# A change to a kernel

A Trainium2 kernel in raw Bass for eight cores. Each change is traced through the code before it is run; then its result is given, and at the end why.

## The inputs

From the reference program:

~~~python
kernel_name = 'mk_conv_preact_d1_conv_nhwc64_936563'
_drawn_inputs = setup_inputs
def setup_inputs(seed: int = 0):
    np.random.seed(seed)
    _w = jnp.asarray
    def _rec_inputs():
        import jax
        import jax.numpy as jnp
        _gk = jax.random.key(seed)
        x = -1.504e-05 + 0.9999 * jax.random.normal(jax.random.fold_in(_gk, 1), (1024, 64, 14, 64), jnp.float32)
        return x
    x = _rec_inputs()
    def _L0_conv_setup():
        import jax, jax.numpy as jnp
        import numpy as np
        EMB = 64
        SEQ = 14
        C = 64
        B = 1024
        LN_EPS = 1e-05
        key = jax.random.key(seed)
        ks = jax.random.split(key, 8)
        s = 1.0 / np.sqrt(EMB)
        return {'x': jax.random.normal(ks[0], (B, C, SEQ, EMB), dtype=jnp.float32), 'w_c': jax.random.normal(ks[1], (SEQ, SEQ), dtype=jnp.float32) * (1.0 / np.sqrt(SEQ)), 'Wq': jax.random.normal(ks[2], (EMB, EMB), dtype=jnp.float32) * s, 'bq': jax.random.normal(ks[3], (EMB,), dtype=jnp.float32) * 0.01, 'Wk': jax.random.normal(ks[4], (EMB, EMB), dtype=jnp.float32) * s, 'bk': jax.random.normal(ks[5], (EMB,), dtype=jnp.float32) * 0.01, 'Wv': jax.random.normal(ks[6], (EMB, EMB), dtype=jnp.float32) * s, 'bv': jax.random.normal(ks[7], (EMB,), dtype=jnp.float32) * 0.01, 'ln_g': jnp.ones((SEQ,), dtype=jnp.float32), 'ln_b': jnp.zeros((SEQ,), dtype=jnp.float32)}
    _L0_conv_all = _L0_conv_setup()
    _L0_conv_in = {k: v for k, v in _L0_conv_all.items() if k in ('w_c', 'Wq', 'bq', 'Wk', 'bk', 'Wv', 'bv', 'ln_g', 'ln_b', )}
    del _L0_conv_all
    return {
        "x": x,
        "L0_conv_w_c": _L0_conv_in["w_c"],
        "L0_conv_Wq": _L0_conv_in["Wq"],
        "L0_conv_bq": _L0_conv_in["bq"],
        "L0_conv_Wk": _L0_conv_in["Wk"],
        "L0_conv_bk": _L0_conv_in["bk"],
        "L0_conv_Wv": _L0_conv_in["Wv"],
        "L0_conv_bv": _L0_conv_in["bv"],
        "L0_conv_ln_g": _L0_conv_in["ln_g"],
        "L0_conv_ln_b": _L0_conv_in["ln_b"],
    }
def setup_inputs(seed=0):
    import zlib
    import numpy as np
    out = dict(_drawn_inputs(seed))
    spreads = {'L0_conv_ln_g': (1.0, 0.6), 'L0_conv_ln_b': (0.0, 2.0)}
    factors = {'L0_conv_bq': 57.636, 'L0_conv_bk': 64.0, 'L0_conv_bv': 5.651}
    for name, (base, spread) in spreads.items():
        noise = np.random.default_rng([zlib.crc32(name.encode()), seed]).standard_normal(out[name].shape)
        drawn = base * np.exp(spread * noise) if base else spread * noise
        out[name] = jnp.asarray(drawn.astype(out[name].dtype))
    for name, factor in factors.items():
        out[name] = (out[name] * factor).astype(out[name].dtype)
    return out
~~~

## The kernel

This version passes the check below.

~~~python
from contextlib import ExitStack
import numpy as np
import concourse.bass as bass
from concourse import mybir
F32 = mybir.dt.float32
ALU = mybir.AluOpType
ACT = mybir.ActivationFunctionType
AX_X = mybir.AxisListType.X
CORES = 8
P = 128
QUAD = 32
PAIR = 2
SETS = 2
SIDES = 2
UNIT = 2
SIDE_BLOCKS = 8
FOUR = 64
OWN, OTHER = 0, 1
X_SLOTS = 16
XS_SLOTS = 4
W_SLOTS = 4
RES_SLOTS = 4
B_SLOTS = 16
BD_SLOTS = 2
Z_LAG = 7
O_LAG = 8
STATS_LEAD = 5
GN_PAIRS = 2
GN_GROUP = 2
GN_EPS = 1e-5
LN_EPS = 1e-5
def conv_preact_kernel(nc, x_t, x_rows, consts, out_t, SEQ, EMB):
    NP, _, COLS = x_t.shape
    ROWS = PAIR * SEQ
    DATA = 2 * ROWS
    GROUPS = COLS // DATA
    HALF = GROUPS // 2 * DATA
    N = GROUPS
    BLOCKS = SIDE_BLOCKS
    NB = UNIT * N
    NU = NP // UNIT
    SCALE = float(EMB) ** -0.5
    assert NP % UNIT == 0 and NP % GN_PAIRS == 0 and UNIT == GN_PAIRS and GROUPS == 2 * BLOCKS
    TALL = QUAD * (SETS - 1) + ROWS
    assert SETS * EMB == P and ROWS <= QUAD and DATA <= FOUR and HALF <= 448 and UNIT * N * SEQ <= 448
    with ExitStack() as ctx:
        def sb(name, shape, dt=F32):
            return ctx.enter_context(nc.sbuf_tensor(name, shape, dt))
        def psum(name, shape):
            return ctx.enter_context(nc.psum_tensor(name, shape, F32))
        def sem(name):
            return ctx.enter_context(nc.semaphore(name))
        layout, width = const_layout(SEQ, EMB, NB)
        const = sb("const", [P, width])
        part = {name: const[0:rows, at:at + n] for name, (at, rows, n) in layout.items()}
        aw = sb("aw", [P, 2, EMB])
        a_bd = sb("a_bd", [P, P])
        w_col = sb("w_col", [P, 1])
        g_all = sb("g_all", [P, NB, SEQ])
        b_all = sb("b_all", [P, NB, SEQ])
        half_all = part["half"].rearrange("p (n s) -> p n s", s=PAIR)
        minus_half = sb("minus_half", [P, 2, GN_PAIRS])
        three = sb("three", [P, NB])
        ln_eps = sb("ln_eps", [P, 1])
        xt = sb("xt", [P, X_SLOTS, COLS])
        res = sb("res", [P, RES_SLOTS, 2 * HALF])
        xs = sb("xs", [P, XS_SLOTS, SETS, BLOCKS, EMB])
        a_wts = sb("a_wts", [P, W_SLOTS, EMB])
        v_wts = sb("v_wts", [P, W_SLOTS, EMB])
        zt = sb("zt", [P, 2, 2, HALF])
        hbd = sb("hbd", [P, 2, 2 * GROUPS, SETS, QUAD])
        stats = sb("stats", [P, 2, SIDES, 6])
        moments = sb("moments", [P, 2, GN_PAIRS, 2])
        gnsq = sb("gnsq", [P, 2, GN_PAIRS])
        gvar = sb("gvar", [P, 2, GN_PAIRS])
        gve = sb("gve", [P, 2, GN_PAIRS])
        gneg = sb("gneg", [P, 2, B_SLOTS])
        gscale = sb("gscale", [P, 2, B_SLOTS])
        gshift = sb("gshift", [P, B_SLOTS])
        h_bias = sb("h_bias", [P, B_SLOTS])
        o_bias = sb("o_bias", [P, B_SLOTS])
        en = sb("en", [P, 2, 2, UNIT, BLOCKS, PAIR, SEQ])
        esum = sb("esum", [P, NB])
        cent = sb("cent", [P, NB, SEQ])
        cg = sb("cg", [P, NB, SEQ])
        sq = sb("sq", [P, NB, SEQ])
        ssum = sb("ssum", [P, NB])
        lve = sb("lve", [P, NB])
        lln = sb("lln", [P, NB])
        lrs0 = sb("lrs0", [P, NB])
        nw = [sb(f"nw{n}", [P, NB]) for n in range(3)]
        lrs = sb("lrs", [P, NB])
        t1 = sb("t1", [P, NB, SEQ])
        t2 = sb("t2", [P, NB, SEQ])
        tmax = sb("tmax", [P, NB])
        t3 = sb("t3", [P, NB, SEQ])
        ex = sb("ex", [P, NB, SEQ])
        den = sb("den", [P, NB])
        rden = sb("rden", [P, NB])
        rden_s = sb("rden_s", [P, NB, PAIR])
        att = sb("att", [P, NB, QUAD])
        att_t = sb("att_t", [P, 2, 2, UNIT, BLOCKS, QUAD])
        att_bd = sb("att_bd", [P, BD_SLOTS, SETS, 2, UNIT, BLOCKS, QUAD])
        ps_h = psum("ps_h", [P, SIDES, 512])
        ps_z = psum("ps_z", [P, 2, 512])
        ps_e = psum("ps_e", [P, 512])
        ps_m = psum("ps_m", [P, 512])
        ps_o = psum("ps_o", [P, 2, 512])
        mixed = ps_m[:, 0:NB * SEQ].rearrange("p (n k) -> p n k", k=SEQ)
        at_small = NB * SEQ
        at_bias = at_small + 4 * GN_PAIRS
        group_moments = ps_m[:, at_small:at_bias].rearrange("p (o n t) -> p o n t", o=2, t=2)
        h_sums = ps_m[:, at_bias:at_bias + GN_PAIRS]
        o_sums = ps_m[:, at_bias + GN_PAIRS:at_bias + 2 * GN_PAIRS]
        const_loaded = sem("const_loaded")
        cleared = sem("cleared")
        scaled = sem("scaled")
        weights_mm = sem("weights_mm")
        weights_done = sem("weights_done")
        xt_loaded = [sem(f"xt_loaded{k}") for k in range(X_SLOTS)]
        stored = [sem(f"stored{k}") for k in range(RES_SLOTS)]
        att_moved = [sem(f"att_moved{k}") for k in range(BD_SLOTS)]
        bn_ready = sem("bn_ready")
        aggr_ready = sem("aggr_ready")
        square_ready = sem("square_ready")
        xs_loaded = [sem(f"xs_loaded{k}") for k in range(XS_SLOTS)]
        gm_mm = sem("gm_mm")
        gneg_ready = sem("gneg_ready")
        gnsq_ready = sem("gnsq_ready")
        gvar_ready = sem("gvar_ready")
        gve_ready = sem("gve_ready")
        gscale_ready = sem("gscale_ready")
        gshift_ready = sem("gshift_ready")
        a_wts_ready = sem("a_wts_ready")
        v_wts_ready = sem("v_wts_ready")
        bias_mm = sem("bias_mm")
        h_bias_ready = sem("h_bias_ready")
        o_bias_ready = sem("o_bias_ready")
        h_mm = sem("h_mm")
        z_mm = sem("z_mm")
        zt_ready = sem("zt_ready")
        hbd_ready = sem("hbd_ready")
        e_mm = sem("e_mm")
        en_ready = sem("en_ready")
        mix_mm = sem("mix_mm")
        esum_ready = sem("esum_ready")
        cent_ready = sem("cent_ready")
        cg_ready = sem("cg_ready")
        sq_ready = sem("sq_ready")
        ssum_ready = sem("ssum_ready")
        lve_ready = sem("lve_ready")
        lln_ready = sem("lln_ready")
        lrs0_ready = sem("lrs0_ready")
        nw_ready = sem("nw_ready")
        lrs_ready = sem("lrs_ready")
        t1_ready = sem("t1_ready")
        t2_ready = sem("t2_ready")
        tmax_ready = sem("tmax_ready")
        t3_ready = sem("t3_ready")
        ex_ready = sem("ex_ready")
        den_ready = sem("den_ready")
        rden_ready = sem("rden_ready")
        rdens_ready = sem("rdens_ready")
        att_ready = sem("att_ready")
        att_t_ready = sem("att_t_ready")
        o_mm = sem("o_mm")
        res_ready = sem("res_ready")
        DMA = 16
        CLEARED = 9
        WEIGHTS = 3 + SETS
        MOVES = 2 * SETS * 2
        block = ctx.enter_context(nc.Block())
        def after(eng, semaphore, value):
            if value > 0:
                eng.wait_ge(semaphore, value)
        def has(q):
            return 0 <= q < NP
        def unit(u):
            return 0 <= u < NU
        def fills(q, slots=X_SLOTS):
            return (q // slots + 1) * DMA
        def moves(u):
            return (u // BD_SLOTS + 1) * MOVES * DMA
        def groups(q):
            return q // GN_PAIRS + 1
        def columns(q, at=0, n=COLS):
            return xt[:, q % X_SLOTS, at:at + n]
        def batch(b):
            return slice(EMB * b, EMB * b + EMB)
        def other(b):
            return batch(SETS - 1 - b)
        STEPS = range(-STATS_LEAD, NP + O_LAG)
        @block.sync
        def _(sp):
            def load(q):
                sp.dma_start(columns(q), x_t[q]).then_inc(xt_loaded[q % X_SLOTS], DMA)
            def load_rows(q):
                k = q % XS_SLOTS
                after(sp, z_mm, q - XS_SLOTS + 1)
                for c in range(2):
                    sp.dma_start(xs[FOUR * c:FOUR * c + DATA, k].rearrange("p b i e -> p (b i e)"),
                                 x_rows[q, c]).then_inc(xs_loaded[k], DMA)
            def store(q):
                k = q % RES_SLOTS
                sp.wait_ge(res_ready, 2 * (q + 1))
                sp.dma_start(out_t[q], res[:, k]).then_inc(stored[k], DMA)
            def move_attention(u):
                k = u % BD_SLOTS
                sp.wait_ge(att_t_ready, u + 1)
                after(sp, z_mm, UNIT * (u - BD_SLOTS + 1))
                for c in range(2):
                    for b in range(SETS):
                        for j in range(2):
                            rows, to = FOUR * c + QUAD * b, FOUR * c + ROWS * j
                            sp.dma_start(att_bd[to:to + ROWS, k, b, j].rearrange("p u i w -> p (u i w)"),
                                         att_t[rows:rows + ROWS, u % 2, j].rearrange("p u i w -> p (u i w)")
                                         ).then_inc(att_moved[k], DMA)
            for q in range(X_SLOTS):
                load(q)
            for q in range(XS_SLOTS - 1):
                load_rows(q)
            for q in STEPS:
                o, u = q - O_LAG, (q - STATS_LEAD) // UNIT
                if q - Z_LAG + XS_SLOTS - 1 >= XS_SLOTS - 1 and has(q - Z_LAG + XS_SLOTS - 1):
                    load_rows(q - Z_LAG + XS_SLOTS - 1)
                if has(o):
                    store(o)
                    if has(o + X_SLOTS):
                        load(o + X_SLOTS)
                if q % UNIT == 1 and unit(u):
                    move_attention(u)
            for k in range(RES_SLOTS):
                sp.wait_ge(stored[k], len(range(k, NP, RES_SLOTS)) * DMA)
        @block.gpsimd
        def _(pool):
            nc.gpsimd.memset(minus_half[:], -0.5).then_inc(cleared, 1)
            nc.gpsimd.memset(three[:], 3.0).then_inc(cleared, 1)
            nc.gpsimd.memset(ln_eps[:], LN_EPS).then_inc(cleared, 1)
            nc.gpsimd.memset(att[:], 0.0).then_inc(cleared, 1)
            nc.gpsimd.memset(a_bd[:], 0.0).then_inc(cleared, 1)
            nc.gpsimd.memset(att_bd[:], 0.0).then_inc(cleared, 1)
            pool.wait_ge(cleared, CLEARED)
            def scaled_norm_weights():
                pool.wait_ge(const_loaded, DMA)
                nc.gpsimd.tensor_scalar(g_all[:], part["ln_g"].unsqueeze(1).to_broadcast([P, NB, SEQ]), SCALE / 2,
                                        None, ALU.mult).then_inc(scaled, 1)
                nc.gpsimd.tensor_scalar(b_all[:], part["ln_b"].unsqueeze(1).to_broadcast([P, NB, SEQ]), SCALE,
                                        None, ALU.mult).then_inc(scaled, 1)
                pool.wait_ge(scaled, 2)
            def group_scale(q):
                k = q % B_SLOTS
                pool.wait_ge(gvar_ready, groups(q))
                after(pool, gscale_ready, groups(q - GN_PAIRS))
                nc.gpsimd.tensor_scalar(gve[:], gvar[:], 0.0, GN_EPS, ALU.max, ALU.add).then_inc(gve_ready, 1)
                pool.wait_ge(gve_ready, groups(q))
                after(pool, o_bias_ready, groups(q - B_SLOTS))
                after(pool, v_wts_ready, q - B_SLOTS + GN_PAIRS)
                nc.gpsimd.tensor_tensor(gscale[:, :, k:k + GN_PAIRS], gve[:], minus_half[:],
                                        ALU.pow).then_inc(gscale_ready, 1)
                pool.wait_ge(gscale_ready, groups(q))
                nc.gpsimd.tensor_tensor(gshift[:, k:k + GN_PAIRS], gneg[:, OWN, k:k + GN_PAIRS],
                                        gscale[:, OWN, k:k + GN_PAIRS], ALU.mult).then_inc(gshift_ready, 1)
            def softmax_shift(u):
                pool.wait_ge(tmax_ready, u + 1)
                after(pool, ex_ready, u)
                nc.gpsimd.tensor_tensor(t3[:], t2[:], tmax[:].unsqueeze(2).to_broadcast([P, NB, SEQ]),
                                        ALU.subtract).then_inc(t3_ready, 1)
            def centred_times_weight(u):
                pool.wait_ge(cent_ready, u + 1)
                after(pool, t1_ready, u)
                nc.gpsimd.tensor_tensor(cg[:], cent[:], g_all[:], ALU.mult).then_inc(cg_ready, 1)
            def normalise_attention(u):
                pool.wait_ge(rden_ready, u + 1)
                nc.gpsimd.tensor_tensor(rden_s[:], rden[:].unsqueeze(2).to_broadcast([P, NB, PAIR]), half_all,
                                        ALU.mult).then_inc(rdens_ready, 1)
                pool.wait_ge(rdens_ready, u + 1)
                after(pool, att_t_ready, u)
                nc.gpsimd.tensor_tensor(
                    att[:, :, 0:ROWS].rearrange("p n (s k) -> p n s k", s=PAIR),
                    ex[:].unsqueeze(2).to_broadcast([P, NB, PAIR, SEQ]),
                    rden_s[:].unsqueeze(3).to_broadcast([P, NB, PAIR, SEQ]),
                    ALU.mult).then_inc(att_ready, 1)
            def layer_norm(u):
                pool.wait_ge(lrs0_ready, u + 1)
                pool.wait_ge(lve_ready, u + 1)
                nc.gpsimd.tensor_tensor(nw[0][:], lrs0[:], lrs0[:], ALU.mult).then_inc(nw_ready, 1)
                pool.wait_ge(nw_ready, 3 * u + 1)
                nc.gpsimd.tensor_tensor(nw[1][:], nw[0][:], lve[:], ALU.mult).then_inc(nw_ready, 1)
                pool.wait_ge(nw_ready, 3 * u + 2)
                nc.gpsimd.tensor_tensor(nw[2][:], three[:], nw[1][:], ALU.subtract).then_inc(nw_ready, 1)
                pool.wait_ge(nw_ready, 3 * u + 3)
                nc.gpsimd.tensor_tensor(lrs[:], nw[2][:], lrs0[:], ALU.mult).then_inc(lrs_ready, 1)
                pool.wait_ge(cg_ready, u + 1)
                pool.wait_ge(lrs_ready, u + 1)
                nc.gpsimd.tensor_tensor(t1[:], cg[:], lrs[:].unsqueeze(2).to_broadcast([P, NB, SEQ]),
                                        ALU.mult).then_inc(t1_ready, 1)
                pool.wait_ge(t1_ready, u + 1)
                after(pool, t3_ready, u)
                nc.gpsimd.tensor_tensor(t2[:], t1[:], b_all[:], ALU.add).then_inc(t2_ready, 1)
            for q in STEPS:
                u = q // UNIT - 1
                if q == -1:
                    scaled_norm_weights()
                if q % UNIT == 0:
                    if has(q + 2):
                        group_scale(q + 2)
                    if unit(u - 1):
                        softmax_shift(u - 1)
                    if unit(u):
                        centred_times_weight(u)
                else:
                    if unit(u - 1):
                        normalise_attention(u - 1)
                    if unit(u):
                        layer_norm(u)
        @block.scalar
        def _(act):
            act.dma_start(const[:], consts).then_inc(const_loaded, DMA)
            nc.scalar.preload_act_table_set("natural_log_exp_and_others")
            act.wait_ge(cleared, CLEARED)
            def energies_out(q):
                act.wait_ge(e_mm, q + 1)
                after(act, mix_mm, (q // UNIT - 2) + 1)
                nc.scalar.activation(en[:, q // UNIT % 2, :, q % UNIT].rearrange("p j i s k -> p j i (s k)"),
                                     ps_e[:, 0:HALF].rearrange("p (j i w) -> p j i w", j=2, w=ROWS),
                                     ACT.Copy).then_inc(en_ready, 1)
            def h_out(q):
                k = q % B_SLOTS
                act.wait_ge(h_mm, SETS * (q + 1))
                act.wait_ge(h_bias_ready, groups(q))
                after(act, e_mm, q - 1)
                for b in range(SETS):
                    nc.scalar.activation(
                        hbd[batch(b), q % 2, :, b, 0:ROWS].rearrange("p (y h) w -> p y h w", y=SIDES),
                        ps_h[batch(b), :, 0:HALF].rearrange("p y (h w) -> p y h w", w=ROWS),
                        ACT.Identity, bias=h_bias[batch(b), k:k + 1],
                        scale=gscale[batch(b), OWN, k:k + 1]).then_inc(hbd_ready, 1)
            def z_out(q):
                act.wait_ge(z_mm, q + 1)
                after(act, o_mm, SETS * (q - 1))
                nc.scalar.activation(zt[:, q % 2], ps_z[:, :, 0:HALF], ACT.Copy).then_inc(zt_ready, 1)
            def scaled_a(q):
                k = q % B_SLOTS
                act.wait_ge(gscale_ready, groups(q))
                if q == 0:
                    act.wait_ge(weights_done, WEIGHTS)
                after(act, h_mm, SETS * (q - W_SLOTS + 1))
                nc.scalar.activation(a_wts[:, q % W_SLOTS], aw[:, 0], ACT.Copy,
                                     scale=gscale[:, OWN, k:k + 1]).then_inc(a_wts_ready, 1)
            def scaled_v(q):
                k = q % B_SLOTS
                after(act, o_mm, SETS * (q - W_SLOTS + 1))
                nc.scalar.activation(v_wts[:, q % W_SLOTS], aw[:, 1], ACT.Copy,
                                     scale=gscale[:, OTHER, k:k + 1]).then_inc(v_wts_ready, 1)
            def mean_square(q):
                act.wait_ge(aggr_ready, q + 1)
                m, n = q // GN_PAIRS % 2, q % GN_PAIRS
                nc.scalar.activation(moments[:, m, n, 1:2], moments[:, m, n, 0:1], ACT.Identity,
                                     bias=moments[:, m, n, 1:2],
                                     scale=moments[:, m, n, 0:1]).then_inc(square_ready, 1)
            def squares(u):
                act.wait_ge(cent_ready, u + 1)
                after(act, ssum_ready, u)
                nc.scalar.activation(sq[:], cent[:], ACT.Square).then_inc(sq_ready, 1)
            def exponential(u):
                act.wait_ge(t3_ready, u + 1)
                after(act, att_ready, u)
                nc.scalar.activation(ex[:], t3[:], ACT.Exp).then_inc(ex_ready, 1)
            def first_rsqrt(u):
                act.wait_ge(ssum_ready, u + 1)
                nc.scalar.activation(lln[:], ssum[:], ACT.Ln, bias=ln_eps[:, 0:1],
                                     scale=1.0 / SEQ).then_inc(lln_ready, 1)
                after(act, nw_ready, 3 * u)
                nc.scalar.activation(lve[:], ssum[:], ACT.Identity, bias=ln_eps[:, 0:1],
                                     scale=1.0 / SEQ).then_inc(lve_ready, 1)
                act.wait_ge(lln_ready, u + 1)
                after(act, lrs_ready, u)
                nc.scalar.activation(lrs0[:], lln[:], ACT.Exp, scale=-0.5).then_inc(lrs0_ready, 1)
            for q in STEPS:
                u = q // UNIT - 1
                if has(q - 1):
                    energies_out(q - 1)
                if q % UNIT == 1 and unit(u):
                    first_rsqrt(u)
                if has(q - Z_LAG):
                    z_out(q - Z_LAG)
                if q % UNIT == 0 and unit(u - 1):
                    exponential(u - 1)
                if has(q + 2):
                    scaled_a(q + 2)
                if has(q - Z_LAG):
                    scaled_v(q - Z_LAG)
                if q % UNIT == 0 and unit(u):
                    squares(u)
                if has(q + 1):
                    h_out(q + 1)
                if has(q + STATS_LEAD):
                    mean_square(q + STATS_LEAD)
        @block.vector
        def _(dve):
            nc.vector.memset(hbd[:], 0.0).then_inc(cleared, 1)
            nc.vector.memset(ps_m[:], 0.0).then_inc(cleared, 1)
            nc.vector.memset(ps_e[:], 0.0).then_inc(cleared, 1)
            def statistics(q, j):
                k = q % X_SLOTS
                if j == 0:
                    dve.wait_ge(xt_loaded[k], fills(q))
                    after(dve, aggr_ready, q - 1)
                nc.vector.bn_stats(stats[:, q % 2, j], columns(q, HALF * j, HALF)).then_inc(bn_ready, 1)
            def channel_variance(q):
                dve.wait_ge(bn_ready, SIDES * (q + 1))
                after(dve, gm_mm, groups(q - 2 * GN_PAIRS))
                nc.vector.bn_aggr(moments[:, q // GN_PAIRS % 2, q % GN_PAIRS],
                                  stats[:, q % 2].rearrange("p j t -> p (j t)")).then_inc(aggr_ready, 1)
            def group_negated(q):
                k = q % B_SLOTS
                dve.wait_ge(gm_mm, groups(q))
                after(dve, gshift_ready, groups(q - B_SLOTS))
                nc.vector.tensor_scalar(gneg[:, :, k:k + GN_PAIRS], group_moments[:, :, :, 0], -1.0, None,
                                        ALU.mult).then_inc(gneg_ready, 1)
            def group_square(q):
                k = q % B_SLOTS
                dve.wait_ge(gneg_ready, groups(q))
                nc.vector.tensor_tensor(gnsq[:], group_moments[:, :, :, 0], gneg[:, :, k:k + GN_PAIRS],
                                        ALU.mult).then_inc(gnsq_ready, 1)
            def group_variance(q):
                dve.wait_ge(gnsq_ready, groups(q))
                after(dve, gve_ready, groups(q - GN_PAIRS))
                nc.vector.tensor_tensor(gvar[:], group_moments[:, :, :, 1], gnsq[:], ALU.add).then_inc(gvar_ready, 1)
            def biases(q):
                k = q % B_SLOTS
                dve.wait_ge(bias_mm, groups(q))
                if unit(q // UNIT - 2):
                    dve.wait_ge(mix_mm, q // UNIT - 1)
                dve.wait_ge(gscale_ready, groups(q))
                after(dve, hbd_ready, SETS * (q - B_SLOTS + GN_PAIRS))
                after(dve, res_ready, 2 * (q - B_SLOTS + GN_PAIRS))
                nc.vector.scalar_tensor_tensor(out=h_bias[:, k:k + GN_PAIRS], in0=h_sums, scalar=w_col[:, 0:1],
                                               in1=gscale[:, OWN, k:k + GN_PAIRS], op0=ALU.add,
                                               op1=ALU.mult).then_inc(h_bias_ready, 1)
                nc.vector.tensor_scalar(o_bias[:, k:k + GN_PAIRS], o_sums, part["bv"], None,
                                        ALU.add).then_inc(o_bias_ready, 1)
            def row_sums(u):
                dve.wait_ge(mix_mm, u + 1)
                nc.vector.reduce_sum(esum[:], mixed, AX_X).then_inc(esum_ready, 1)
            def centre(u):
                dve.wait_ge(esum_ready, u + 1)
                after(dve, cg_ready, u)
                after(dve, sq_ready, u)
                nc.vector.scalar_tensor_tensor(
                    out=cent[:], in0=esum[:].unsqueeze(2).to_broadcast([P, NB, SEQ]), scalar=-1.0 / SEQ,
                    in1=mixed, op0=ALU.mult, op1=ALU.add).then_inc(cent_ready, 1)
            def square_sums(u):
                dve.wait_ge(sq_ready, u + 1)
                after(dve, lrs0_ready, u)
                nc.vector.reduce_sum(ssum[:], sq[:], AX_X).then_inc(ssum_ready, 1)
            def maxima(u):
                dve.wait_ge(t2_ready, u + 1)
                nc.vector.reduce_max(tmax[:], t2[:], AX_X).then_inc(tmax_ready, 1)
            def denominators(u):
                dve.wait_ge(ex_ready, u + 1)
                nc.vector.reduce_sum(den[:], ex[:], AX_X).then_inc(den_ready, 1)
            def reciprocals(u):
                dve.wait_ge(den_ready, u + 1)
                after(dve, rdens_ready, u)
                nc.vector.reciprocal(rden[:], den[:]).then_inc(rden_ready, 1)
            def transpose_attention(u):
                dve.wait_ge(att_ready, u + 1)
                if unit(u - 2):
                    dve.wait_ge(att_moved[u % BD_SLOTS], moves(u - 2))
                nc.vector.transpose(att_t[:, u % 2].rearrange("p j u i c -> p (j u i c)"),
                                    att[:].rearrange("p n c -> p (n c)")).then_inc(att_t_ready, 1)
            def result(q):
                k = q % B_SLOTS
                dve.wait_ge(o_mm, SETS * (q + 1))
                after(dve, stored[q % RES_SLOTS], fills(q - RES_SLOTS, RES_SLOTS))
                for c in range(2):
                    nc.vector.scalar_tensor_tensor(
                        out=res[:, q % RES_SLOTS].rearrange("p (i c w) -> p i c w", c=2, w=DATA)[:, :, c],
                        in0=ps_o[:, c, 0:HALF].rearrange("p (i w) -> p i w", w=DATA), scalar=o_bias[:, k:k + 1],
                        in1=columns(q).rearrange("p (i c w) -> p i c w", c=2, w=DATA)[:, :, c],
                        op0=ALU.add, op1=ALU.add).then_inc(res_ready, 1)
            def product_of_weights():
                dve.wait_ge(const_loaded, DMA)
                dve.wait_ge(cleared, CLEARED)
                nc.vector.tensor_copy(aw[:, 1], part["wv"]).then_inc(weights_done, 1)
                dve.wait_ge(weights_mm, 2 * SETS)
                nc.vector.tensor_copy(aw[:, 0], ps_h[:, 0, 0:EMB]).then_inc(weights_done, 1)
                for b in range(SETS):
                    nc.vector.tensor_copy(a_bd[batch(b), batch(b)], ps_h[batch(b), 0, 0:EMB]).then_inc(weights_done, 1)
                nc.vector.tensor_copy(w_col[:], ps_h[:, 0, EMB:EMB + 1]).then_inc(weights_done, 1)
            for q in STEPS:
                u = q // UNIT - 1
                s = q + STATS_LEAD
                even = q % UNIT == 0
                if q == -4:
                    product_of_weights()
                if even and unit(u - 1):
                    maxima(u - 1)
                if not even and unit(u - 1):
                    denominators(u - 1)
                if has(s):
                    statistics(s, 0)
                if not even and unit(u - 1):
                    reciprocals(u - 1)
                if has(q - O_LAG) and has(s):
                    result(q - O_LAG)
                if has(s):
                    statistics(s, 1)
                if even:
                    if unit(u):
                        row_sums(u)
                    if has(s):
                        channel_variance(s)
                    if unit(u):
                        centre(u)
                    if has(q + 2):
                        biases(q + 2)
                    if unit(u):
                        square_sums(u)
                    if has(q - O_LAG) and not has(s):
                        result(q - O_LAG)
                else:
                    if has(q + 3):
                        group_negated(q + 3)
                    if has(s):
                        channel_variance(s)
                    if has(q + 3):
                        group_square(q + 3)
                    if unit(u - 1):
                        transpose_attention(u - 1)
                    if has(q + 3):
                        group_variance(q + 3)
                    if has(q - O_LAG) and not has(s):
                        result(q - O_LAG)
        @block.tensor
        def _(pe):
            pe.wait_ge(const_loaded, DMA)
            for b in range(SETS):
                nc.tensor.matmul(ps_h[batch(b), 0, 0:EMB], part["wq"], part["wk"],
                                 start=True, stop=True).then_inc(weights_mm, 1)
                nc.tensor.matmul(ps_h[batch(b), 0, EMB:EMB + 1], part["wk"], part["bq"],
                                 start=True, stop=True).then_inc(weights_mm, 1)
            pe.wait_ge(weights_done, WEIGHTS)
            pe.wait_ge(cleared, CLEARED)
            def attended(q):
                u = q // UNIT
                pe.wait_ge(att_moved[u % BD_SLOTS], moves(u))
                pe.wait_ge(xs_loaded[q % XS_SLOTS], 2 * fills(q, XS_SLOTS))
                after(pe, zt_ready, q)
                for i in range(BLOCKS):
                    for c in range(2):
                        for b in range(SETS):
                            rows = slice(FOUR * c, FOUR * c + DATA)
                            z = nc.tensor.matmul(ps_z[other(b), c, i * DATA:(i + 1) * DATA],
                                                 xs[rows, q % XS_SLOTS, b, i],
                                                 att_bd[rows, u % BD_SLOTS, b, :, q % UNIT, i, 0:ROWS],
                                                 start=True, stop=True)
                z.then_inc(z_mm, 1)
            def group_means(q):
                m = q // GN_PAIRS % 2
                pe.wait_ge(square_ready, q + GN_PAIRS)
                after(pe, gvar_ready, groups(q - GN_PAIRS))
                after(pe, o_bias_ready, groups(q - GN_PAIRS))
                after(pe, cent_ready, q // UNIT - 2)
                nc.tensor.matmul(group_moments[:, OWN], part["group"], moments[:, m], start=True, stop=True)
                nc.tensor.matmul(group_moments[:, OTHER], part["group_other"], moments[:, m], start=True,
                                 stop=True).then_inc(gm_mm, 1)
            def bias_products(q):
                k = q % B_SLOTS
                pe.wait_ge(gshift_ready, groups(q))
                nc.tensor.matmul(h_sums, a_bd[:], gshift[:, k:k + GN_PAIRS], start=True, stop=True)
                nc.tensor.matmul(o_sums, part["wv_bd"], gshift[:, k:k + GN_PAIRS], start=True,
                                 stop=True).then_inc(bias_mm, 1)
            def mixing(u):
                pe.wait_ge(en_ready, UNIT * (u + 1))
                after(pe, cent_ready, u)
                for s in range(PAIR):
                    m = nc.tensor.matmul(mixed, part[f"mix{s}"],
                                         en[:, u % 2, :, :, :, s].rearrange("p j u i k -> p (j u i) k"),
                                         start=s == 0, stop=s == PAIR - 1)
                m.then_inc(mix_mm, 1)
            def wait_for_h(q):
                pe.wait_ge(a_wts_ready, q + 1)
                pe.wait_ge(xt_loaded[q % X_SLOTS], fills(q))
                after(pe, hbd_ready, SETS * q)
            def wait_for_outputs(q):
                pe.wait_ge(v_wts_ready, q + 1)
                pe.wait_ge(zt_ready, q + 1)
                after(pe, res_ready, 2 * q)
            def h_columns(q, b, j):
                h = nc.tensor.matmul(ps_h[batch(b), j, 0:HALF], a_wts[batch(b), q % W_SLOTS],
                                     columns(q, HALF * j, HALF)[batch(b)], start=True, stop=True)
                if j == SIDES - 1:
                    h.then_inc(h_mm, 1)
            def outputs(q, b, c):
                o = nc.tensor.matmul(ps_o[batch(b), c, 0:HALF], v_wts[other(b), q % W_SLOTS],
                                     zt[other(b), q % 2, c], start=True, stop=True)
                if c == 1:
                    o.then_inc(o_mm, 1)
            def energies(q):
                pe.wait_ge(hbd_ready, SETS * (q + 1))
                after(pe, en_ready, q)
                for j in range(2):
                    for i in range(BLOCKS):
                        for c in range(2):
                            g, m = 2 * i + c, BLOCKS * j + i
                            e = nc.tensor.matmul(ps_e[FOUR * c:FOUR * c + TALL, m * ROWS:(m + 1) * ROWS],
                                                 hbd[:, q % 2, 2 * g + j].rearrange("p b w -> p (b w)")[:, 0:TALL],
                                                 columns(q, g * DATA + j * ROWS, ROWS), start=True, stop=True)
                e.then_inc(e_mm, 1)
            for q in STEPS:
                u = q // UNIT - 1
                if has(q - Z_LAG):
                    attended(q - Z_LAG)
                if has(q + 1):
                    wait_for_h(q + 1)
                if has(q - O_LAG):
                    wait_for_outputs(q - O_LAG)
                for j in range(SIDES):
                    for b in range(SETS):
                        if has(q + 1):
                            h_columns(q + 1, b, j)
                        if has(q - O_LAG):
                            outputs(q - O_LAG, b, j)
                if q % UNIT == 1 and has(q + 3):
                    group_means(q + 3)
                if q % UNIT == 0 and has(q + 2):
                    bias_products(q + 2)
                if q % UNIT == 0 and unit(u):
                    mixing(u)
                if has(q):
                    energies(q)
def const_layout(seq, emb, nb):
    widths = {"group": (P, P), "group_other": (P, P), "mix0": (P, P), "mix1": (P, P), "wv": (P, emb), "wv_bd": (P, P), "wq": (emb, emb),
              "wk": (emb, emb),
              "bq": (emb, 1), "bv": (P, 1), "ln_g": (P, seq), "ln_b": (P, seq), "half": (P, nb * PAIR)}
    at, layout = 0, {}
    for name, (rows, n) in widths.items():
        layout[name] = (at, rows, n)
        at += n
    return layout, at
def packed(w_c, Wq, bq, Wk, bk, Wv, bv, ln_g, ln_b, nb):
    seq, emb = w_c.shape[0], Wq.shape[0]
    layout, width = const_layout(seq, emb, nb)
    const = np.zeros((P, width), np.float32)
    def put(name, a):
        at, rows, n = layout[name]
        const[0:rows, at:at + n] = a
    row = np.arange(P)
    group = np.where(row[:, None] // GN_GROUP == row[None, :] // GN_GROUP, np.float32(1 / GN_GROUP), 0)
    put("group", group)
    put("group_other", np.roll(group, emb, 1))
    for s in range(PAIR):
        mix = np.zeros((P, P), np.float32)
        for r in range(P // QUAD):
            at = slice(QUAD * r + seq * s, QUAD * r + seq * (s + 1))
            mix[at, at] = w_c.T
        put(f"mix{s}", mix)
    put("wv", np.tile(Wv.T, (SETS, 1)))
    wv_bd = np.zeros((P, P), np.float32)
    for b in range(SETS):
        wv_bd[emb * b:emb * (b + 1), emb * b:emb * (b + 1)] = Wv.T
    put("wv_bd", wv_bd)
    put("wq", Wq)
    put("wk", Wk)
    put("bq", bq[:, None])
    put("bv", np.tile(bv, SETS)[:, None])
    put("ln_g", ln_g[None, :])
    put("ln_b", ln_b[None, :])
    half = np.stack([(row % QUAD) // seq == s for s in range(PAIR)], 1).astype(np.float32)
    put("half", np.tile(half, nb))
    return const
def kernel(x, L0_conv_w_c, L0_conv_Wq, L0_conv_bq, L0_conv_Wk, L0_conv_bk, L0_conv_Wv, L0_conv_bv,
           L0_conv_ln_g, L0_conv_ln_b):
    import concourse.bacc as bacc
    from concourse.bass_utils import run_bass_kernel_spmd
    B, C, SEQ, EMB = x.shape
    share = B // CORES
    pairs, slots = share // SETS, C // (SIDES * PAIR)
    data = 2 * PAIR * SEQ
    x = np.asarray(x).reshape(CORES, pairs, SETS, C, SEQ, EMB)
    consts = packed(*(np.asarray(a) for a in (
        L0_conv_w_c, L0_conv_Wq, L0_conv_bq, L0_conv_Wk, L0_conv_bk, L0_conv_Wv, L0_conv_bv,
        L0_conv_ln_g, L0_conv_ln_b)), UNIT * slots)
    cores = []
    for c in range(CORES):
        turned = x[c].transpose(0, 1, 4, 2, 3).reshape(pairs, SETS * EMB, C * SEQ)
        rows = x[c].reshape(pairs, SETS, SIDE_BLOCKS, 2, data, EMB).transpose(0, 3, 4, 1, 2, 5)
        cores.append({"in_x_t": np.ascontiguousarray(turned),
                      "in_x_rows": np.ascontiguousarray(rows).reshape(pairs, 2, data, -1), "in_consts": consts})
    nc = bacc.Bacc("TRN2", target_bir_lowering=False, num_devices=CORES)
    args = [nc.dram_tensor(name, a.shape, mybir.dt.from_np(a.dtype), kind="ExternalInput").ap()
            for name, a in cores[0].items()]
    args.append(nc.dram_tensor("out_t", (pairs, P, C * SEQ), F32, kind="ExternalOutput").ap())
    conv_preact_kernel(nc, *args, SEQ, EMB)
    r = run_bass_kernel_spmd(nc, cores, core_ids=list(range(CORES)))
    out = np.stack([r.results[c]["out_t"] for c in range(CORES)])
    return np.ascontiguousarray(
        out.reshape(CORES, pairs, SETS, EMB, C, SEQ).transpose(0, 1, 2, 4, 5, 3)).reshape(B, C, SEQ, EMB)
~~~

## The check

Each version is built for the chip and then run in the instruction-level simulator with its race detector on. The run must end, and the outputs must be finite and agree with the reference within bounds. A version can fail by a data race, a semaphore race, a deadlock, NaN or inf, wrong values, a read of memory that it has not written, or a refusal by the build. The simulator fills memory that was never written with NaN and refuses most reads of bytes that still belong to an earlier tile.

## Change 1, to the kernel above

~~~diff
--- before.py
+++ after.py
@@ -16,14 +16,14 @@
 SIDE_BLOCKS = 8
 FOUR = 64
 OWN, OTHER = 0, 1
-X_SLOTS = 16
+X_SLOTS = 18
 XS_SLOTS = 4
 W_SLOTS = 4
 RES_SLOTS = 4
 B_SLOTS = 16
-BD_SLOTS = 2
-Z_LAG = 7
-O_LAG = 8
+BD_SLOTS = 3
+Z_LAG = 8
+O_LAG = 9
 STATS_LEAD = 5
 GN_PAIRS = 2
 GN_GROUP = 2
@@ -467,7 +467,7 @@
             def transpose_attention(u):
                 dve.wait_ge(att_ready, u + 1)
                 if unit(u - 2):
-                    dve.wait_ge(att_moved[u % BD_SLOTS], moves(u - 2))
+                    dve.wait_ge(att_moved[(u - 2) % BD_SLOTS], moves(u - 2))
                 nc.vector.transpose(att_t[:, u % 2].rearrange("p j u i c -> p (j u i c)"),
                                     att[:].rearrange("p n c -> p (n c)")).then_inc(att_t_ready, 1)
             def result(q):
~~~

### Trace

1. The hunks, in order.
 - `X_SLOTS = 18`: `xt` slots, `xt_loaded` semaphores, `fills(q)`, `columns(q)`, and the SP line `load(o + X_SLOTS)`.
 - `BD_SLOTS = 3`: `att_bd` slots, `att_moved` semaphores, `moves(u)`, and the wait in `move_attention`.
 - `Z_LAG = 8`, `O_LAG = 9`: the steps of `attended`, `z_out`, `scaled_v`, `load_rows`, `outputs`, `result` and `store`, and the end of `STEPS`.
 - `transpose_attention` waits on `att_moved[(u - 2) % BD_SLOTS]`.

2. Sizes: NP=64, COLS=896, HALF=448, ROWS=28, NB=32, NU=32. Does SBUF hold the growth? In floats per partition, `xt` is 18·896=16128, `att_bd` 3·2048=6144, `res` 3584, `xs` 4096, `hbd` 4096, `zt` and `en` 1792 each, `att_t` 2048, `att` 1024, `const` 926, and the rest about 5440. That is about 47070 floats, 184 KiB. The Trainium skill's SBUF page gives about 208 KiB usable, so it fits. Three more semaphores leave the total near 85, under the 256 on the core, of which some are reserved.

3. Ring `xt`. SP at step q runs `store(q-9)` and then `load(q+9)` into the same slot, since (q-9)%18 = (q+9)%18. Can an old reader remain? `store` waits `res_ready` ≥ 2(o+1). `result(o)` needed `o_mm`, and PE issues `energies(o)` at step o, well before `outputs(o)` at o+9; the tensor engine page says matmuls complete in program order. The DVE's statistics precede too. The first reload is `load(18)` at q=9; `statistics(18)` is at q=13 and waits `fills(18)`=32. The last is `load(63)` at q=54, with statistics at q=58. Closed.

4. Ring `att_bd`. `move_attention(u)` is at SP step 2u+5; `attended(2u)` and `attended(2u+1)` are at PE steps 2u+8 and 2u+9.
 - u=0,1,2 go at q=5,7,9 to slots 0,1,2, with z thresholds ≤ 0.
 - u=3 at q=11 takes slot 0 and waits `z_mm` ≥ 2(3-3+1)=2, so pairs 0 and 1 have finished reading it. PE reaches pair 1 at step 9, so SP is not blocked by its own later work.
 - u=31 at q=67 takes slot 1 and waits `z_mm` ≥ 58; pair 57 is at PE step 65.
 The zero blocks of slot 2 come from `memset(att_bd[:], 0.0)`, which covers all slots; Pool waits `cleared` before the work that leads to `att_t_ready`. Closed.

5. Does `moves` count one use? Each move issues 2·2·2=8 DMAs, so 128 per use. u=0, 3, 6 give 128, 256, 384 on `att_moved[0]`. Can move 3 help satisfy PE's wait for move 0? It is issued only after `z_mm` ≥ 2, after both pairs of unit 0 passed their waits. No.

6. `att_t` still has two slots. `transpose(u)` overwrites what move u-2 read. For u=2 the wait is `att_moved[0]` ≥ 128; for u=3, `att_moved[1]` ≥ 128; for u=5, slot 3%3=0 with `moves(3)`=256; for u=31, slot 29%3=2 with `moves(29)`=10·128. These are the indices `move_attention` increments. Can move u+1, the next on that semaphore, increment early? It waits `att_t_ready` ≥ u+2, after transpose u+1, which follows this wait on the DVE. Closed.

7. Ring `xs`: initial rows 0..2; SP at q=8 loads 3, at q=9 loads 4 after `z_mm` ≥ 1 (pair 0, PE step 8), and at q=68 loads 63 after `z_mm` ≥ 60 (pair 59, step 67). No row is skipped or doubled, and attended(3) is at q=11. Closed.

8. B_SLOTS stayed 16 while lags grew. Is a bias slot reused too early, or does its guard stall? `group_scale(q+2)` waits `v_wts_ready` ≥ q-12; pair q-13 is scaled at ACT step q-5. `biases(q+2)` waits `res_ready` ≥ 2(q-12); `result(q-13)` ran at DVE step q-4. Both guards are explicit and already past, so there is neither race nor cycle.

9. Cross-engine cycle? PE step q needs `zt_ready` ≥ q-8 and `v_wts_ready` ≥ q-8, from ACT step q-1, and `res_ready` ≥ 2(q-9), from DVE step q-1. ACT's `z_out(q-8)` needs `attended(q-8)`, first on PE at step q. DVE's `result(q-9)` needs `outputs(q-9)` of PE step q, which needs no later DVE step. O_LAG−Z_LAG is still 1, so `zt`, `v_wts`, `ps_z` and `ps_o` waits keep their distances. At step 2u+5 SP stores pair 2u-4 before move u; that store needs moves up to u-2. Closed.

10. Tail: `STEPS` ends at 72; `attended(63)` is at 71, `outputs`, `result` and `store` of 63 at 72. SP's final waits cover all stores. Closed.

11. No fault found. The riskiest access is the transpose into `att_t` beside a three-slot semaphore ring, closed by `att_moved[(u - 2) % BD_SLOTS], moves(u - 2)`. The forecast is a pass.

Verdict before the run: it passes the check (chance of passing: 95 in 100).

### Result

The version passed the check. It also gave the right result on a Trainium2 chip.

## Why change 1 passed

A near version deadlocked:

~~~text
DeadlockException: Deadlock detected!
simulate(): machine quiescent with 14 timeline(s) still parked — deadlock:
  Core 0: DVE waits for SP, SP waits for DVE.
  Core 0: DVE is stuck at I-3666 (StreamTranspose, kernel.py:471): att_moved2 (Sem129) is 0 and must be >= 128. SP I-103 (DMACopy, kernel.py:215) would add 16, but SP is stuck at it; 79 more instructions would add to it.
  Core 0: SP is stuck at I-103 (DMACopy, kernel.py:215): att_t_ready (Sem175) is 2 and must be >= 3. DVE I-3666 (StreamTranspose, kernel.py:471) would add 1, but DVE is stuck at it; 29 more instructions would add to it.
[cut]
~~~

From that version to this one:

~~~diff
--- before.py
+++ after.py
@@ -468,5 +468,5 @@
                 dve.wait_ge(att_ready, u + 1)
                 if unit(u - 2):
-                    dve.wait_ge(att_moved[u % BD_SLOTS], moves(u - 2))
+                    dve.wait_ge(att_moved[(u - 2) % BD_SLOTS], moves(u - 2))
                 nc.vector.transpose(att_t[:, u % 2].rearrange("p j u i c -> p (j u i c)"),
                                     att[:].rearrange("p n c -> p (n c)")).then_inc(att_t_ready, 1)
~~~

The place most likely to break is the reuse of `att_t`, which keeps two slots, `att_t[:, u % 2]`, while its reader's semaphores become a ring of `BD_SLOTS = 3`. Transpose u overwrites what move u-2 read. The code's rule is that the wait must name the semaphore that the earlier move increments. `move_attention(u - 2)` increments `att_moved[(u - 2) % BD_SLOTS]`, and the changed wait names that index with `moves(u - 2)`.

The near version kept `att_moved[u % BD_SLOTS]`. At u=2 it waits for slot 2 to reach `moves(0)` = 128, but move 0 increments slot 0. Move 2 is the first to raise slot 2, and it waits `att_t_ready` ≥ 3, which transpose 2 must supply. The message names this cycle: `att_moved2` is 0 against 128, and `att_t_ready` is 2 against 3, each engine stuck at the other's source.

In the first kernel `BD_SLOTS` was 2, so `u % 2` and `(u - 2) % 2` were the same index.

The larger lags hold as well. `load(o + X_SLOTS)` follows the store of the pair it replaces, and `move_attention` waits `z_mm` ≥ 2(u-2), so move 3 waits for pairs 0 and 1.

The trace in hindsight. Step 6 decided it: its values for u=2, 3, 5 and 31 recount as slots 0, 1, 0, 2 and 128, 128, 256, 1280. It also shows that move u+1, the next user of the semaphore, cannot increment early.

One number is off. Step 2 says the semaphores come to "near 85"; the declarations give 18+4+3+4 in the rings and 49 single ones, 78, still under the 256 on the core, of which some are reserved. Its float total, 47070 or about 184 KiB, recounts to within two floats.

The slot, step and threshold values of steps 3 to 5 and 7 to 10 agree with the code. The pass settles the doubts about a cycle, and the chip's right result agrees. No step rested on left-out lines.

To carry over. When a semaphore ring's length is changed while the buffer its wait protects keeps another length, check that the wait's index and count are those of the earlier use that increments it, at the first reuse.
